# A change to a kernel

A Trainium2 kernel in raw Bass. Each change is traced through the code before it is run; then its result is given, and at the end why.

## The inputs

From the reference program:

~~~python
kernel_name = 'mk_adaln_d1_jaxref_r4_4b7ff3'
_drawn_inputs = setup_inputs
def setup_inputs(seed: int=0):
    np.random.seed(seed)
    _w = jnp.asarray
    def _L0_attn_setup():
        import jax, jax.numpy as jnp
        import numpy as np
        B, S, D = (4, 512, 256)
        key = jax.random.key(seed)
        kx, kq, kk, kv = jax.random.split(key, 4)
        bound = float(np.sqrt(6.0 / (D + D)))
        return {'x': jax.random.normal(kx, (B, S, D), dtype=jnp.float32), 'WQ': jax.random.uniform(kq, (D, D), jnp.float32, -bound, bound), 'WK': jax.random.uniform(kk, (D, D), jnp.float32, -bound, bound), 'WV': jax.random.uniform(kv, (D, D), jnp.float32, -bound, bound)}
    _L0_attn_in = _L0_attn_setup()
    def _L0_ffn_setup():
        import jax, jax.numpy as jnp
        import numpy as np
        D_MODEL = 256
        M = 64
        INNER = 16
        key = jax.random.key(seed)
        ks = jax.random.split(key, 9)
        def init(k, shape, fan_in):
            bound = 1.0 / np.sqrt(fan_in)
            return jax.random.uniform(k, shape, jnp.float32, -bound, bound)
        x = jax.random.normal(ks[0], (16, 1024, D_MODEL), dtype=jnp.float32)
        Win = init(ks[1], (D_MODEL, M), D_MODEL)
        bin_ = init(ks[2], (M,), D_MODEL)
        W1 = init(ks[3], (M, INNER), 1)
        b1 = init(ks[4], (M, INNER), 1)
        W2 = init(ks[5], (M, INNER), INNER)
        b2 = init(ks[6], (M,), INNER)
        Wout = init(ks[7], (M, D_MODEL), M)
        bout = init(ks[8], (D_MODEL,), M)
        return {'x': x, 'Win': Win, 'bin_': bin_, 'W1': W1, 'b1': b1, 'W2': W2, 'b2': b2, 'Wout': Wout, 'bout': bout}
    _L0_ffn_in = _L0_ffn_setup()
    _L0_c = _w((lambda *s: np.random.randn(*s).astype(np.float32) * 0.05)(8, 256))
    _L0_wmod = _w((lambda *s: np.random.randn(*s).astype(np.float32) * 0.05)(256, 6 * 256) * 256 ** (-0.5))
    _d = {'L0_attn_x': _L0_attn_in['x'], 'L0_attn_WQ': _L0_attn_in['WQ'], 'L0_attn_WK': _L0_attn_in['WK'], 'L0_attn_WV': _L0_attn_in['WV'], 'L0_ffn_Win': _L0_ffn_in['Win'], 'L0_ffn_bin_': _L0_ffn_in['bin_'], 'L0_ffn_W1': _L0_ffn_in['W1'], 'L0_ffn_b1': _L0_ffn_in['b1'], 'L0_ffn_W2': _L0_ffn_in['W2'], 'L0_ffn_b2': _L0_ffn_in['b2'], 'L0_ffn_Wout': _L0_ffn_in['Wout'], 'L0_ffn_bout': _L0_ffn_in['bout'], 'L0_c': _L0_c, 'L0_wmod': _L0_wmod}
    _x0 = _d['L0_attn_x']
    _d['L0_attn_x'] = jax.random.normal(jax.random.fold_in(jax.random.key(seed), 1), (8, 512, 256), dtype=_x0.dtype)
    del _x0
    return _d
def setup_inputs(seed=0):
    import zlib
    import numpy as np
    out = dict(_drawn_inputs(seed))
    spreads = {}
    factors = {'L0_ffn_Win': 3.397, 'L0_ffn_bin_': 8.0, 'L0_ffn_W1': 3.351, 'L0_ffn_bout': 3.224}
    for name, (base, spread) in spreads.items():
        noise = np.random.default_rng([zlib.crc32(name.encode()), seed]).standard_normal(out[name].shape)
        drawn = base * np.exp(spread * noise) if base else spread * noise
        out[name] = jnp.asarray(drawn.astype(out[name].dtype))
    for name, factor in factors.items():
        out[name] = (out[name] * factor).astype(out[name].dtype)
    return out
~~~

## The kernel

This version passes the check below. Parts that the changes do not touch are left out, as marked.

~~~python
import concourse.bass as bass
from concourse import mybir
from contextlib import ExitStack
def adaln_layer(nc, x, WQ, WK, WV, Win, bin_, W1, b1, W2, b2, Wout, bout, c, wmod, out):
    fp32, fp32r, bf16 = mybir.dt.float32, mybir.dt.float32r, mybir.dt.bfloat16
    ALU, ACT, AX = mybir.AluOpType, mybir.ActivationFunctionType, mybir.AxisListType
    B, S, D = x.shape
    P = 128
    NT = S // P
    KD = D // P
    M, INNER = W1.shape
    NJ = INNER // 2
    HALF = NT // 2
    SCALE = float(D) ** -0.5
    EPS = 1e-5
    GATE_MIN = 0.25
    MASKED = -1.0e38
    SA, CA, GA, SB, CB, GB = range(6)
    MIN_N = 256
    RING = 8
    ctx = ExitStack()
    with ctx:
        def sb(name, shape, dt=fp32):
            return ctx.enter_context(nc.sbuf_tensor(name, shape, dt))
        def sem(name):
            return ctx.enter_context(nc.semaphore(name))
        def f(ap):
            return ap.bitcast(fp32)
        ident = sb("ident", [P, P])
        ident_bf = sb("ident_bf", [P, P], bf16)
        mask_bf = sb("mask_bf", [P, P], bf16)
        minus_half = sb("minus_half", [P, NT])
        ones2 = sb("ones2", [2, P], fp32r)
# ... lines 34 to 42 left out
        win = sb("win", [P, KD, 2, M])
        wout = sb("wout", [P, D])
        w1c = sb("w1c", [P, NJ])
        b1c = sb("b1c", [P, NJ])
        w2c = sb("w2c", [P, NJ])
        b2c = sb("b2c", [P, 1])
        binc = sb("binc", [P, 1])
        relu_bias = sb("relu_bias", [P, NJ])
# ... lines 51 to 57 left out
        mod = sb("mod", [P, 4, KD, B])
# ... lines 59 to 68 left out
        gates = sb("gates", [P, B, 2, D])
        bout2 = sb("bout2", [2, B, D], fp32r)
        xs = sb("xs", [P, B, NT, D])
        stat = [sb(f"stat{n}", [P, NT, 6]) for n in (1, 2)]
        mv = [sb(f"mv{n}", [P, NT, 2]) for n in (1, 2)]
        veps = [sb(f"veps{n}", [P, NT]) for n in (1, 2)]
        rstd = [sb(f"rstd{n}", [P, NT]) for n in (1, 2)]
        negmean = [sb(f"negmean{n}", [P, NT]) for n in (1, 2)]
        xn = [sb(f"xn{n}", [P, NT, D]) for n in (1, 2)]
        h_full = [sb(f"h_full{n}", [P, KD, S]) for n in (1, 2)]
# ... lines 79 to 85 left out
        den = sb("den", [P, NT])
        rden = sb("rden", [P, NT])
        probs = [sb(f"probs{i}", [P, (i + 1) * P]) for i in range(NT)]
        GROUPS = [[0, 1], [2], [3]]
        pt_hi = [sb(f"pt_hi{g}", [P, sum(i + 1 for i in q), P], fp32r) for g, q in enumerate(GROUPS)]
        pt_lo = [sb(f"pt_lo{g}", [P, sum(i + 1 for i in q), P], fp32r) for g, q in enumerate(GROUPS)]
        NG = len(GROUPS)
        y = sb("y", [P, NT, D])
        ffn = sb("ffn", [P, NT, D])
        relu = [sb(f"relu{k}", [P, S]) for k in range(RING)]
        acc = sb("acc", [P, S])
        wog = sb("wog", [P, D])
        def pt_slot(i, j):
            g = next(n for n, q in enumerate(GROUPS) if i in q)
            return g, sum(k + 1 for k in GROUPS[g] if k < i) + j
        def bank(name):
            return ctx.enter_context(nc.psum_tensor(name, [P, S], fp32))
        A = [bank("A0"), bank("A1")]
        SC = [bank("B0"), bank("B1")]
        C = [bank("C0"), bank("C1")]
        E = [bank("D0"), bank("D1")]
        gate_dram = nc.dram_tensor("gate_scratch", [B, 2 * D], fp32)
        bout_dram = nc.dram_tensor("bout_scratch", [2, B, D], fp32)
# ... lines 109 to 120 left out
        aggr_d = [sem(f"aggr_d{n}") for n in (1, 2)]
        veps_d = [sem(f"veps_d{n}") for n in (1, 2)]
        rstd_p = [sem(f"rstd_p{n}") for n in (1, 2)]
        negmean_d = [sem(f"negmean_d{n}") for n in (1, 2)]
        xn_p = [sem(f"xn_p{n}") for n in (1, 2)]
        xT_pe = [sem(f"xT_pe{n}") for n in (1, 2)]
        h_full_a = [sem(f"h_full_a{n}") for n in (1, 2)]
        h_hi_a, h_lo_d = sem("h_hi_a"), sem("h_lo_d")
        t_pe, t_hi_a, t_lo_d = sem("t_pe"), sem("t_hi_a"), sem("t_lo_d")
        v_pe, v_hi_a, v_lo_d = sem("v_pe"), sem("v_hi_a"), sem("v_lo_d")
        sc_pe, max_d, exp_a = sem("sc_pe"), sem("max_d"), sem("exp_a")
        pt_pe, pt_hi_a, pt_lo_d = sem("pt_pe"), sem("pt_hi_a"), sem("pt_lo_d")
        rden_d, pv_pe, y_d, x2_p = sem("rden_d"), sem("pv_pe"), sem("y_d"), sem("x2_p")
        s_pe, relu_a, acc_d = sem("s_pe"), sem("relu_a"), sem("acc_d")
        wog_p = sem("wog_p")
        o_pe, ffn_a, fin_p, stored = sem("o_pe"), sem("ffn_a"), sem("fin_p"), sem("stored")
        block = ctx.enter_context(nc.Block())
        LAST_LAG = 3
        def steps(step):
            for i in range(-1, B + LAST_LAG):
                step(i, lambda b: 0 <= b < B)
        @block.sync
        def _(sp):
            x_v = x.rearrange("b (i p) d -> p b i d", p=P)
            out_v = out.rearrange("b (i p) d -> p b i d", p=P)
            def load(b):
                sp.dma_start(xs[:, b, :, :], x_v[:, b, :, :]).then_inc(x_in, 16)
            def store(b, h):
                sp.wait_ge(fin_p, 2 * b + h + 1)
                sp.dma_start(out_v[:, b, HALF * h:HALF * (h + 1), :],
                             xs[:, b, HALF * h:HALF * (h + 1), :]).then_inc(stored, 16)
            load(0)
            sp.dma_start(wq[:, :, :], WQ.rearrange("(k p) e -> p k e", p=P)).then_inc(wqk_in, 16)
            sp.dma_start(wk[:, :, :], WK.rearrange("(k p) e -> p k e", p=P)).then_inc(wqk_in, 16)
            sp.dma_start(wv[:, :, :], WV.rearrange("(k p) e -> p k e", p=P)).then_inc(wv_in, 16)
            for r in range(2):
                sp.dma_start(win[:, :, r, :], Win.rearrange("(k p) m -> p k m", p=P)).then_inc(win_in, 16)
            sp.wait_ge(b2_zero, 1)
            for r in range(2):
                q = slice(r * M, (r + 1) * M)
                sp.dma_start(w1c[q, :], W1[:, r * NJ:(r + 1) * NJ]).then_inc(small_in, 16)
                sp.dma_start(b1c[q, :], b1[:, r * NJ:(r + 1) * NJ]).then_inc(small_in, 16)
                sp.dma_start(w2c[q, :], W2[:, r * NJ:(r + 1) * NJ]).then_inc(small_in, 16)
                sp.dma_start(binc[q, :], bin_.rearrange("(m a) -> m a", a=1)).then_inc(small_in, 16)
                sp.dma_start(wout[q, :], Wout[:, :]).then_inc(small_in, 16)
            sp.dma_start(b2c[0:M, :], b2.rearrange("(m a) -> m a", a=1)).then_inc(small_in, 16)
            for b in (1, 2):
                sp.wait_ge(x_in, 16 * b)
                load(b)
            sp.wait_ge(gate_rows, 1)
            sp.dma_start(gate_dram[:, :], gate[:, :, :].rearrange("b n d -> b (n d)")).then_inc(gate_out, 16)
            sp.wait_ge(gate_out, 16)
            sp.dma_start(gates[:, :, :, :].rearrange("p b n d -> p (b n d)"),
                         gate_dram[:, :].rearrange("b n -> (b n)").partition_broadcast(P)).then_inc(gates_in, 16)
            sp.wait_ge(bout_steps, 3)
            sp.dma_start(bout_dram[0, :, :], f(boutg_hi[:, :])).then_inc(bout_out, 16)
            sp.dma_start(bout_dram[1, :, :], f(boutg_lo[:, :])).then_inc(bout_out, 16)
            sp.wait_ge(bout_out, 32)
            sp.dma_start(f(bout2[:, :, :]), bout_dram[:, :, :]).then_inc(bout2_in, 16)
            def step(i, live):
                if live(i + 3):
                    sp.wait_ge(x_in, 16 * (i + 3))
                    load(i + 3)
                if live(i - 3):
                    store(i - 3, 0)
                    store(i - 3, 1)
            steps(lambda i, live: step(i, live) if i >= 0 else None)
            sp.wait_ge(stored, 2 * B * 16)
        @block.gpsimd
        def _(pool):
            pool.memset(b2c[:, :], 0.0).then_inc(b2_zero, 1)
            pool.memset(ident[:, :], 0.0).then_inc(consts, 1)
            pool.memset(mask_bf[:, :], 0.0).then_inc(consts, 1)
            pool.memset(minus_half[:, :], -0.5).then_inc(consts, 1)
            pool.memset(f(ones2[:, :]), 1.0).then_inc(consts, 1)
            pool.memset(ident_bf[:, :], 0.0).then_inc(consts, 1)
            pool.wait_ge(consts, 5)
            for m in (ident, ident_bf):
                pool.affine_select(out=m[:, :], in_=m[:, :], compare_op=ALU.not_equal, fill=1.0, base=0,
                                   pattern=[[-1, P]], channel_multiplier=1).then_inc(consts, 1)
            pool.affine_select(out=mask_bf[:, :], in_=mask_bf[:, :], compare_op=ALU.is_ge, fill=MASKED, base=0,
                               pattern=[[-1, P]], channel_multiplier=1).then_inc(consts, 1)
            def rsqrt(n, b):
                pool.wait_ge(veps_d[n], b + 1)
                if first(b):
                    pool.wait_ge(xn_p[n], NT * b)
                pool.tensor_tensor(rstd[n][:, :], veps[n][:, :], minus_half[:, :], ALU.pow).then_inc(rstd_p[n], 1)
            def normalise(n, b):
                pool.wait_ge(negmean_d[n], b + 1)
                pool.wait_ge(rstd_p[n], b + 1)
                if first(b):
                    pool.wait_ge(xT_pe[n], KD * b)
                for i in range(NT):
                    pool.tensor_scalar(xn[n][:, i, :], xs[:, b, i, :], negmean[n][:, i:i + 1], rstd[n][:, i:i + 1],
                                       ALU.add, ALU.mult).then_inc(xn_p[n], 1)
            def first(b):
                return not (isinstance(b, int) and b == 0)
            def gate_wout(b):
                if not first(b):
                    pool.wait_ge(small_in, 11 * 16)
                    pool.wait_ge(gates_in, 16)
                if first(b):
                    pool.wait_ge(o_pe, 2 * b)
                pool.tensor_tensor(wog[:, :], wout[:, :], gates[:, b, 1, :], ALU.mult).then_inc(wog_p, 1)
            def add_attention(b, h):
                pool.wait_ge(y_d, NT * b + HALF * (h + 1))
                q = slice(HALF * h, HALF * (h + 1))
                pool.tensor_tensor(xs[:, b, q, :], xs[:, b, q, :], y[:, q, :], ALU.add).then_inc(x2_p, 1)
            def finish(b, h):
                pool.wait_ge(ffn_a, 2 * b + h + 1)
                q = slice(HALF * h, HALF * (h + 1))
                pool.tensor_tensor(xs[:, b, q, :], xs[:, b, q, :], ffn[:, q, :], ALU.add).then_inc(fin_p, 1)
            def start_sum(b):
                if not first(b):
                    pool.wait_ge(small_in, 11 * 16)
                pool.wait_ge(relu_a, NJ * b + 1)
                if first(b):
                    pool.wait_ge(o_pe, 2 * b)
                pool.tensor_scalar(acc[:, :], relu[0][:, :], w2c[:, 0:1], b2c[:, 0:1], ALU.mult,
                                   ALU.add).then_inc(acc_d, 1)
            def step(i, live):
                if live(i - 2):
                    add_attention(i - 2, 1)
                if live(i - 3):
                    gate_wout(i - 3)
                if live(i - 2):
                    rsqrt(1, i - 2)
                    normalise(1, i - 2)
                if live(i - 3):
                    finish(i - 3, 0)
                    finish(i - 3, 1)
                if live(i - 1):
                    add_attention(i - 1, 0)
                if live(i - 2):
                    start_sum(i - 2)
                if live(i + 1):
                    rsqrt(0, i + 1)
                    normalise(0, i + 1)
            steps(step)
        @block.scalar
        def _(act):
            act.dma_start(c_sb[:, :], c).then_inc(c_in, 16)
            wm = wmod.rearrange("(k p) (q d) -> p k q d", p=P, d=D)
            act.dma_start(wmod_sb[:, :, SA:CA + 1, :], wm[:, :, SA:CA + 1, :]).then_inc(wmod_in, 16)
            act.dma_start(wmod_sb[:, :, GA:GB + 1, :], wm[:, :, GA:GB + 1, :]).then_inc(wmod2_in, 16)
            act.dma_start(bout_sb[:, :], bout.partition_broadcast(B)).then_inc(bout_in, 16)
            act.wait_ge(cT_sb, 1)
            act.activation(cT_exp[:, :], cT[:, :], ACT.Exp, scale=-1.0).then_inc(c_exped, 1)
            for n, dst in enumerate((wqT, wkT)):
                act.wait_ge(wT_pe, n + 1)
                act.activation(dst[:, :, :], SC[n][:, :].rearrange("p (k d) -> p k d", k=KD), ACT.Copy).then_inc(wT_sb, 1)
            act.wait_ge(m_pe, 1)
            act.activation(m_hi[:, :, :], C[0][:, :].rearrange("p (k d) -> p k d", k=KD), ACT.Copy,
                           scale=SCALE).then_inc(m_hi_sb, 1)
            def modulate(n, b):
                for k in range(KD):
                    act.wait_ge(xT_pe[n], KD * b + k + 1)
                    if n == 0 and first(b) is False and k == 0:
                        act.wait_ge(mod_sb, 1)
                    if n == 1 and first(b) is False and k == 0:
                        act.wait_ge(mod_sb, 2)
                    if first(b) and k == 0:
                        act.wait_ge(h_lo_d if n == 0 else s_pe, (KD if n == 0 else 1) * b)
                    act.activation(h_full[n][:, k, :], (A, E)[n][k][:, :], ACT.Identity,
                                   bias=mod[:, 2 * n, k, b:b + 1],
                                   scale=mod[:, 2 * n + 1, k, b:b + 1]).then_inc(h_full_a[n], 1)
            def first(b):
                return not (isinstance(b, int) and b == 0)
            def round_h(b, k):
                if k == 0 and first(b):
                    act.wait_ge(sc_pe, NT * b)
                    act.wait_ge(v_pe, 2 * b)
                act.wait_ge(h_full_a[0], KD * b + k + 1)
                act.activation(h_hi[:, k, :], h_full[0][:, k, :], ACT.Copy).then_inc(h_hi_a, 1)
            def exps(b, i):
                act.wait_ge(max_d, NT * b + i + 1)
                if first(b):
                    act.wait_ge(pt_pe, NG * b)
                    act.wait_ge(rden_d, b)
                act.activation(probs[i][:, :], SC[i % 2][:, 0:(i + 1) * P], ACT.Exp, bias=negmax[:, i:i + 1],
                               accum_out=den[:, i:i + 1]).then_inc(exp_a, 1)
            def round_pt(b, g):
                n = pt_hi[g].shape[1]
                act.wait_ge(pt_pe, NG * b + g + 1)
                if first(b):
                    act.wait_ge(pv_pe, 2 * b)
                act.activation(pt_hi[g][:, :, :], C[g % 2][:, 0:n * P].rearrange("p (n q) -> p n q", q=P),
                               ACT.Copy).then_inc(pt_hi_a, 1)
            def round_t(b, m):
                act.wait_ge(t_pe, KD * b + m + 1)
                if first(b):
                    act.wait_ge(sc_pe, NT * b)
                act.activation(t_hi[:, m, :], A[m][:, :], ACT.Copy).then_inc(t_hi_a, 1)
            def round_v(b, h):
                act.wait_ge(v_pe, 2 * b + h + 1)
                if first(b):
                    act.wait_ge(pv_pe, 2 * b)
                act.activation(v_hi[:, HALF * h:HALF * (h + 1), :], A[h][:, :].rearrange("p (i d) -> p i d", d=D),
                               ACT.Copy).then_inc(v_hi_a, 1)
            def copy_ffn(b, h):
                act.wait_ge(o_pe, 2 * b + h + 1)
                if first(b):
                    act.wait_ge(fin_p, 2 * (b - 1) + h + 1)
                act.activation(ffn[:, HALF * h:HALF * (h + 1), :], E[1 - h][:, :].rearrange("p (i d) -> p i d", d=D),
                               ACT.Copy).then_inc(ffn_a, 1)
            def relus(b, j):
                if j == 0:
                    act.wait_ge(s_pe, b + 1)
                    if not first(b):
                        act.wait_ge(rbias, 2)
                n = NJ * b + j
                if first(b) or j >= RING:
                    act.wait_ge(acc_d, n - RING + 1)
                act.activation(relu[j % RING][:, :], E[0][:, :], ACT.Relu, bias=relu_bias[:, j:j + 1],
                               scale=w1c[:, j:j + 1]).then_inc(relu_a, 1)
            def step(i, live):
                if live(i - 3):
                    relus(i - 3, 4)
                if live(i - 1):
                    exps(i - 1, 0)
                if live(i - 3):
                    relus(i - 3, 5)
                if live(i - 1):
                    exps(i - 1, 1)
                    round_v(i - 1, 0)
                if live(i - 3):
                    relus(i - 3, 6)
                if live(i - 1):
                    exps(i - 1, 2)
                    round_v(i - 1, 1)
                if live(i - 3):
                    relus(i - 3, 7)
                if live(i - 1):
                    exps(i - 1, 3)
                    round_pt(i - 1, 0)
                    round_pt(i - 1, 1)
                if live(i):
                    modulate(0, i)
                if live(i - 3):
                    copy_ffn(i - 3, 0)
                    copy_ffn(i - 3, 1)
                if live(i):
                    round_h(i, 0)
                    round_h(i, 1)
                if live(i - 1):
                    round_pt(i - 1, 2)
                if live(i - 2):
                    modulate(1, i - 2)
                if live(i):
                    round_t(i, 0)
                if live(i - 2):
                    relus(i - 2, 0)
                    relus(i - 2, 1)
                if live(i):
                    round_t(i, 1)
                if live(i - 2):
                    relus(i - 2, 2)
                    relus(i - 2, 3)
            steps(step)
        @block.tensor
        def _(pe):
            def three(dst, lhs, rhs, parts, inc=None, open_=False):
                n = len(parts)
                for q, part in enumerate(parts):
                    lh, ll, rh, rl = lhs[0](part), lhs[1](part), rhs[0](part), rhs[1](part)
                    pe.matmul(dst, ll, rh, start=(q == 0), stop=False)
                    pe.matmul(dst, lh, rl, start=False, stop=False)
                    mm = pe.matmul(dst, lh, rh, start=False, stop=(q == n - 1 and not open_))
                return mm
            def first(b):
                return not (isinstance(b, int) and b == 0)
            pe.wait_ge(consts, 8)
            pe.wait_ge(c_in, 16)
            for k in range(KD):
                mm = pe.transpose(E[0][:, k * B:(k + 1) * B], c_sb[:, k * P:(k + 1) * P], ident[0:B, 0:B])
            mm.then_inc(cT_pe, 1)
            pe.wait_ge(wqk_in, 32)
            for n, w in enumerate((wq, wk)):
# ... lines 399 to 403 left out
            def make_m():
                pe.wait_ge(wT_sb, 2)
                for d in range(KD):
                    for e in range(KD):
                        mm = pe.matmul(C[0][:, d * D:(d + 1) * D], wqT[:, e, d * P:(d + 1) * P], wkT[:, e, :],
                                       start=(e == 0), stop=(e == KD - 1))
                mm.then_inc(m_pe, 1)
            def modulation(n, qs):
                if n == 1:
# ... lines 413 to 415 left out
                for q, which in enumerate(qs):
                    for k in range(KD):
                        for e in range(KD):
                            col = ((2 * n + q) * KD + k) * B
                            mm = pe.matmul(E[1][:, col:col + B], wmod_sb[:, e, which, k * P:(k + 1) * P],
                                           siluT[:, e, :], start=(e == 0), stop=(e == KD - 1))
                mm.then_inc(mod_pe, 1)
            def transpose_x(n, b):
                pe.wait_ge(xn_p[n], NT * (b + 1))
                if n == 0 and first(b):
                    pe.wait_ge(v_lo_d, 2 * b)
                if n == 1:
                    pe.wait_ge(gate_steps, 3)
                    if first(b):
                        pe.wait_ge(ffn_a, 2 * b)
                for k in range(KD):
                    for i in range(NT):
                        mm = pe.transpose((A, E)[n][k][:, i * P:(i + 1) * P], xn[n][:, i, k * P:(k + 1) * P], ident[:, :])
                    mm.then_inc(xT_pe[n], 1)
            def project_t(b, m):
                if not first(b):
                    pe.wait_ge(m_lo_sb, 1)
                pe.wait_ge(h_lo_d, KD * (b + 1))
                three(A[m][:, :],
                      [lambda k, w=w: w[:, k, m * P:(m + 1) * P] for w in (m_hi, m_lo)],
                      [lambda k, w=w: w[:, k, :] for w in (h_hi, h_lo)], range(KD)).then_inc(t_pe, 1)
            def project_v(b, h):
                if not first(b):
                    pe.wait_ge(w_lo_sb, 1)
                pe.wait_ge(t_lo_d, KD * b + h + 1)
                for n in range(HALF):
                    i = HALF * h + n
                    mm = three(A[h][:, n * D:(n + 1) * D],
                               [lambda k, w=w, i=i: w[:, k, i * P:(i + 1) * P] for w in (h_hi, h_lo)],
                               [lambda k, w=w: w[:, k, :] for w in (wv_hi, wv_lo)], range(KD))
                mm.then_inc(v_pe, 1)
            def scores(b, i):
                if i == 0:
                    pe.wait_ge(t_lo_d, KD * (b + 1))
                if first(b) or i >= 2:
                    pe.wait_ge(exp_a, NT * b + i - 1)
                width = max((i + 1) * P, MIN_N)
                dst = SC[i % 2]
                three(dst[:, 0:width],
                      [lambda k, w=w: w[:, k, i * P:(i + 1) * P] for w in (t_hi, t_lo)],
                      [lambda k, w=w: w[:, k, 0:width] for w in (h_hi, h_lo)], range(KD), open_=True)
                pe.matmul(dst[:, i * P:(i + 1) * P], ident_bf[:, :], mask_bf[:, :], start=False,
                          stop=True).then_inc(sc_pe, 1)
            def transpose_p(b, g):
                pe.wait_ge(exp_a, NT * b + GROUPS[g][-1] + 1)
                if g < 2:
                    if first(b):
                        pe.wait_ge(y_d, NT * b)
                else:
                    pe.wait_ge(pt_lo_d, NG * b + 1)
                for i in GROUPS[g]:
                    for j in range(i + 1):
                        s = pt_slot(i, j)[1]
                        mm = pe.transpose(C[g % 2][:, s * P:(s + 1) * P], probs[i][:, j * P:(j + 1) * P], ident[:, :])
                mm.then_inc(pt_pe, 1)
            def attend(b, h):
                pe.wait_ge(pt_lo_d, NG * b + 2 + h)
                pe.wait_ge(v_lo_d, 2 * b + 1 + h)
                for n in range(HALF):
                    i = HALF * h + n
                    g = pt_slot(i, 0)[0]
                    mm = three(C[1 - h][:, n * D:(n + 1) * D],
                               [lambda j, w=w: w[g][:, pt_slot(i, j)[1], :] for w in (pt_hi, pt_lo)],
                               [lambda j, w=w: w[:, j, :] for w in (v_hi, v_lo)], range(i + 1))
                mm.then_inc(pv_pe, 1)
            def hidden(b):
                if not first(b):
                    pe.wait_ge(win_in, 32)
                pe.wait_ge(h_full_a[1], KD * (b + 1))
                for k in range(KD):
                    mm = pe.matmul(E[0][:, :], win[:, k, :, :].rearrange("p r m -> p (r m)"), h_full[1][:, k, :],
                                   start=(k == 0), stop=(k == KD - 1))
                mm.then_inc(s_pe, 1)
            def output(b, h):
                if h == 0:
                    pe.wait_ge(acc_d, NJ * (b + 1))
                    pe.wait_ge(wog_p, b + 1)
                    if not first(b):
                        pe.wait_ge(bout2_in, 16)
                for n in range(HALF):
                    i = HALF * h + n
                    dst = E[1 - h][:, n * D:(n + 1) * D]
                    pe.matmul(dst, acc[:, i * P:(i + 1) * P], wog[:, :], start=True, stop=False)
                    mm = pe.matmul(dst, ones2[:, :], bout2[:, b, :], start=False, stop=True)
                mm.then_inc(o_pe, 1)
            def set_up_rest():
                pe.wait_ge(wmod2_in, 16)
                modulation(1, (SB, CB))
                modulation(2, (GA, GB))
            def gate_rows_():
                pe.wait_ge(gate_steps, 5)
                for n in range(2):
                    for k in range(KD):
                        mm = pe.transpose(C[1][0:B, n * D + k * P:n * D + (k + 1) * P],
                                          gateT[:, (n * KD + k) * B:(n * KD + k + 1) * B], ident[:, :])
                mm.then_inc(gate_pe, 1)
            def step(i, live):
                if live(i - 1):
                    scores(i - 1, 0)
                    scores(i - 1, 1)
                    project_v(i - 1, 0)
                    scores(i - 1, 2)
                    project_v(i - 1, 1)
                    scores(i - 1, 3)
                    transpose_p(i - 1, 0)
                    transpose_p(i - 1, 1)
                if live(i):
                    transpose_x(0, i)
                if not first(i):
                    set_up_rest()
                if live(i - 3):
                    output(i - 3, 0)
                    output(i - 3, 1)
                if live(i - 1):
                    transpose_p(i - 1, 2)
                    attend(i - 1, 0)
                if live(i - 2):
                    transpose_x(1, i - 2)
                if live(i):
                    project_t(i, 0)
                if not first(i):
                    gate_rows_()
                if live(i - 2):
                    hidden(i - 2)
                if live(i):
                    project_t(i, 1)
                if live(i - 1):
                    attend(i - 1, 1)
            pe.wait_ge(siluT_sb, 1)
            pe.wait_ge(wmod_in, 16)
            modulation(0, (SA, CA))
            make_m()
            def run(i, live):
                if i >= 0:
                    step(i, live)
            steps(run)
        @block.vector
        def _(dve):
            def first(b):
                return not (isinstance(b, int) and b == 0)
            def token_stats(n, b, h):
                if n == 0:
                    dve.wait_ge(x_in, 16 * (b + 1))
                else:
                    dve.wait_ge(x2_p, 2 * b + h + 1)
                if first(b):
                    dve.wait_ge(aggr_d[n], NT * b)
                for i in range(HALF * h, HALF * (h + 1)):
                    dve.bn_stats(stat[n][:, i, :], xs[:, b, i, :]).then_inc(stat_d[n], 1)
            def aggregate(n, b):
                if first(b):
                    dve.wait_ge(veps_d[n], b)
                    dve.wait_ge(negmean_d[n], b)
                for i in range(NT):
                    dve.wait_ge(stat_d[n], NT * b + i + 1)
                    dve.bn_aggr(mv[n][:, i, :], stat[n][:, i, :]).then_inc(aggr_d[n], 1)
                dve.wait_ge(aggr_d[n], NT * (b + 1))
                if first(b):
                    dve.wait_ge(rstd_p[n], b)
                dve.tensor_scalar(veps[n][:, :], mv[n][:, :, 1], EPS, None, ALU.add).then_inc(veps_d[n], 1)
                if first(b):
                    dve.wait_ge(xn_p[n], NT * b)
                dve.tensor_scalar(negmean[n][:, :], mv[n][:, :, 0], -1.0, None, ALU.mult).then_inc(negmean_d[n], 1)
# ... lines 584 to 591 left out
            def low_t(b, m):
                dve.wait_ge(t_hi_a, KD * b + m + 1)
                dve.tensor_tensor(t_lo[:, m, :], A[m][:, :], f(t_hi[:, m, :]), ALU.subtract).then_inc(t_lo_d, 1)
            def low_v(b, h):
                dve.wait_ge(v_hi_a, 2 * b + h + 1)
                q = slice(HALF * h, HALF * (h + 1))
                dve.tensor_tensor(v_lo[:, q, :], A[h][:, :].rearrange("p (i d) -> p i d", d=D), f(v_hi[:, q, :]),
                                  ALU.subtract).then_inc(v_lo_d, 1)
            def row_max(b, i):
                dve.wait_ge(sc_pe, NT * b + i + 1)
                if first(b):
                    dve.wait_ge(exp_a, NT * (b - 1) + i + 1)
                dve.tensor_reduce(negmax[:, i:i + 1], SC[i % 2][:, 0:(i + 1) * P], AX.X, ALU.max,
                                  negate=True).then_inc(max_d, 1)
            def low_pt(b, g):
                n = pt_hi[g].shape[1]
                dve.wait_ge(pt_hi_a, NG * b + g + 1)
                dve.tensor_tensor(pt_lo[g][:, :, :], C[g % 2][:, 0:n * P].rearrange("p (n q) -> p n q", q=P),
                                  f(pt_hi[g][:, :, :]), ALU.subtract).then_inc(pt_lo_d, 1)
            def recip(b):
                dve.wait_ge(exp_a, NT * (b + 1))
                if first(b):
                    dve.wait_ge(y_d, NT * b)
                dve.reciprocal(rden[:, :], den[:, :]).then_inc(rden_d, 1)
            def weigh(b, h):
                if h == 0 and first(b) is False:
                    dve.wait_ge(gates_in, 16)
                dve.wait_ge(rden_d, b + 1)
                dve.wait_ge(pv_pe, 2 * b + h + 1)
                if first(b):
                    dve.wait_ge(x2_p, 2 * b)
                for n in range(HALF):
                    i = HALF * h + n
                    dve.scalar_tensor_tensor(y[:, i, :], C[1 - h][:, n * D:(n + 1) * D], rden[:, i:i + 1],
                                             gates[:, b, 0, :], ALU.mult, ALU.mult).then_inc(y_d, 1)
            def accumulate(b, j):
                n = NJ * b + j
                dve.wait_ge(relu_a, n + 1)
                dve.wait_ge(acc_d, n)
                dve.scalar_tensor_tensor(acc[:, :], relu[j % RING][:, :], w2c[:, j:j + 1], acc[:, :],
                                         ALU.mult, ALU.add).then_inc(acc_d, 1)
            dve.wait_ge(cT_pe, 1)
            dve.tensor_copy(cT[:, :], E[0][:, 0:KD * B]).then_inc(cT_sb, 1)
            dve.wait_ge(c_exped, 1)
            dve.tensor_scalar(cT_den[:, :], cT_exp[:, :], 1.0, None, ALU.add).then_inc(c_steps, 1)
            dve.wait_ge(c_steps, 1)
            dve.reciprocal(cT_sig[:, :], cT_den[:, :]).then_inc(c_steps, 1)
            dve.wait_ge(c_steps, 2)
            dve.tensor_tensor(siluT[:, :, :].rearrange("p k b -> p (k b)"), cT[:, :], cT_sig[:, :],
                              ALU.mult).then_inc(siluT_sb, 1)
            statistics(0, 0)
            def mod_columns(n):
# ... lines 644 to 728 left out
                    accumulate(i - 2, 3)
                if live(i - 1):
                    token_stats(1, i - 1, 0)
            def run(i, live):
                if i == 2:
                    set_up_ffn()
                if i >= 0:
                    step(i, live)
            steps(run)
_IN = ["L0_attn_x", "L0_attn_WQ", "L0_attn_WK", "L0_attn_WV", "L0_ffn_Win", "L0_ffn_bin_", "L0_ffn_W1",
       "L0_ffn_b1", "L0_ffn_W2", "L0_ffn_b2", "L0_ffn_Wout", "L0_ffn_bout", "L0_c", "L0_wmod"]
def kernel(**inputs):
    import numpy as np
    import concourse.bacc as bacc
    from concourse.bass_utils import run_bass_kernel_spmd
    nc = bacc.Bacc("TRN2", target_bir_lowering=False, num_devices=1)
    arrays, args = {}, []
    for name in _IN:
        a = np.ascontiguousarray(inputs[name])
        arrays[name] = a
        args.append(nc.dram_tensor(name, a.shape, mybir.dt.from_np(a.dtype), kind="ExternalInput").ap())
    out = nc.dram_tensor("out", arrays["L0_attn_x"].shape, mybir.dt.float32, kind="ExternalOutput").ap()
    adaln_layer(nc, *args, out)
    return run_bass_kernel_spmd(nc, [arrays], core_ids=[0]).results[0]["out"]
~~~

## The check

Each version is built for the chip and then run in the instruction-level simulator with its race detector on. The run must end, and the outputs must be finite and agree with the reference within bounds. A version can fail by a data race, a semaphore race, a deadlock, NaN or inf, wrong values, a read of memory that it has not written, or a refusal by the build. The simulator fills memory that was never written with NaN and refuses most reads of bytes that still belong to an earlier tile.

## Change 1, to the kernel above

~~~diff
--- before.py
+++ after.py
@@ -17,7 +17,6 @@
     MASKED = -1.0e38
     SA, CA, GA, SB, CB, GB = range(6)
     MIN_N = 256
-    RING = 8
     ctx = ExitStack()
     with ctx:
         def sb(name, shape, dt=fp32):
@@ -92,9 +91,9 @@
         NG = len(GROUPS)
         y = sb("y", [P, NT, D])
         ffn = sb("ffn", [P, NT, D])
-        relu = [sb(f"relu{k}", [P, S]) for k in range(RING)]
-        acc = sb("acc", [P, S])
-        wog = sb("wog", [P, D])
+        relu = [sb(f"relu{k}", [P, S]) for k in range(NJ)]
+        acc = [sb(f"acc{n}", [P, S]) for n in range(2)]
+        wog = [sb(f"wog{n}", [P, D]) for n in range(2)]
         def pt_slot(i, j):
             g = next(n for n, q in enumerate(GROUPS) if i in q)
             return g, sum(k + 1 for k in GROUPS[g] if k < i) + j
@@ -134,10 +133,16 @@
         s_pe, relu_a, acc_d = sem("s_pe"), sem("relu_a"), sem("acc_d")
         wog_p = sem("wog_p")
         o_pe, ffn_a, fin_p, stored = sem("o_pe"), sem("ffn_a"), sem("fin_p"), sem("stored")
+        end_stat, end_aggr, end_var = sem("end_stat"), sem("end_aggr"), sem("end_var")
+        end_rstd, end_xn, end_xT = sem("end_rstd"), sem("end_xn"), sem("end_xT")
+        end_h, end_s, end_relu = sem("end_h"), sem("end_s"), sem("end_relu")
+        end_acc = [sem(f"end_acc{h}") for h in range(2)]
+        end_o, end_fin, end_stored = sem("end_o"), sem("end_fin"), sem("end_stored")
         block = ctx.enter_context(nc.Block())
-        LAST_LAG = 3
+        def expand_bank(b, k):
+            return (A if b == B - 2 else E)[k]
         def steps(step):
-            for i in range(-1, B + LAST_LAG):
+            for i in range(-1, B):
                 step(i, lambda b: 0 <= b < B)
         @block.sync
         def _(sp):
@@ -185,7 +190,14 @@
                     store(i - 3, 0)
                     store(i - 3, 1)
             steps(lambda i, live: step(i, live) if i >= 0 else None)
-            sp.wait_ge(stored, 2 * B * 16)
+            for b in (B - 3, B - 2):
+                store(b, 0)
+                store(b, 1)
+            for i in range(NT):
+                sp.wait_ge(end_fin, i + 1)
+                sp.dma_start(out_v[:, B - 1, i, :], xs[:, B - 1, i, :]).then_inc(end_stored, 16)
+            sp.wait_ge(stored, 2 * (B - 1) * 16)
+            sp.wait_ge(end_stored, NT * 16)
         @block.gpsimd
         def _(pool):
             pool.memset(b2c[:, :], 0.0).then_inc(b2_zero, 1)
@@ -219,9 +231,9 @@
                 if not first(b):
                     pool.wait_ge(small_in, 11 * 16)
                     pool.wait_ge(gates_in, 16)
-                if first(b):
-                    pool.wait_ge(o_pe, 2 * b)
-                pool.tensor_tensor(wog[:, :], wout[:, :], gates[:, b, 1, :], ALU.mult).then_inc(wog_p, 1)
+                if b >= 2:
+                    pool.wait_ge(o_pe, 2 * (b - 1))
+                pool.tensor_tensor(wog[b % 2][:, :], wout[:, :], gates[:, b, 1, :], ALU.mult).then_inc(wog_p, 1)
             def add_attention(b, h):
                 pool.wait_ge(y_d, NT * b + HALF * (h + 1))
                 q = slice(HALF * h, HALF * (h + 1))
@@ -234,9 +246,9 @@
                 if not first(b):
                     pool.wait_ge(small_in, 11 * 16)
                 pool.wait_ge(relu_a, NJ * b + 1)
-                if first(b):
-                    pool.wait_ge(o_pe, 2 * b)
-                pool.tensor_scalar(acc[:, :], relu[0][:, :], w2c[:, 0:1], b2c[:, 0:1], ALU.mult,
+                if b >= 2:
+                    pool.wait_ge(o_pe, 2 * (b - 1))
+                pool.tensor_scalar(acc[b % 2][:, :], relu[0][:, :], w2c[:, 0:1], b2c[:, 0:1], ALU.mult,
                                    ALU.add).then_inc(acc_d, 1)
             def step(i, live):
                 if live(i - 2):
@@ -257,6 +269,42 @@
                     rsqrt(0, i + 1)
                     normalise(0, i + 1)
             steps(step)
+            def end_normalise(h):
+                pool.wait_ge(end_var, 2 * (h + 1))
+                q = slice(HALF * h, HALF * (h + 1))
+                if h == 0:
+                    pool.wait_ge(xn_p[1], NT * (B - 1))
+                pool.tensor_tensor(rstd[1][:, q], veps[1][:, q], minus_half[:, q], ALU.pow).then_inc(end_rstd, 1)
+                pool.wait_ge(end_rstd, h + 1)
+                if h == 0:
+                    pool.wait_ge(xT_pe[1], KD * (B - 1))
+                for i in range(HALF * h, HALF * (h + 1)):
+                    pool.tensor_scalar(xn[1][:, i, :], xs[:, B - 1, i, :], negmean[1][:, i:i + 1], rstd[1][:, i:i + 1],
+                                       ALU.add, ALU.mult).then_inc(end_xn, 1)
+            def end_start_sum(h):
+                pool.wait_ge(end_relu, NJ * h + 1)
+                if h == 0:
+                    pool.wait_ge(o_pe, 2 * (B - 2))
+                q = slice(HALF * P * h, HALF * P * (h + 1))
+                pool.tensor_scalar(acc[(B - 1) % 2][:, q], relu[0][:, q], w2c[:, 0:1], b2c[:, 0:1], ALU.mult,
+                                   ALU.add).then_inc(end_acc[h], 1)
+            add_attention(B - 2, 1)
+            gate_wout(B - 3)
+            rsqrt(1, B - 2)
+            normalise(1, B - 2)
+            gate_wout(B - 2)
+            add_attention(B - 1, 0)
+            start_sum(B - 2)
+            end_normalise(0)
+            add_attention(B - 1, 1)
+            end_normalise(1)
+            finish(B - 3, 0)
+            finish(B - 3, 1)
+            end_start_sum(0)
+            gate_wout(B - 1)
+            finish(B - 2, 0)
+            end_start_sum(1)
+            finish(B - 2, 1)
         @block.scalar
         def _(act):
             act.dma_start(c_sb[:, :], c).then_inc(c_in, 16)
@@ -281,7 +329,7 @@
                         act.wait_ge(mod_sb, 2)
                     if first(b) and k == 0:
                         act.wait_ge(h_lo_d if n == 0 else s_pe, (KD if n == 0 else 1) * b)
-                    act.activation(h_full[n][:, k, :], (A, E)[n][k][:, :], ACT.Identity,
+                    act.activation(h_full[n][:, k, :], (A[k] if n == 0 else expand_bank(b, k))[:, :], ACT.Identity,
                                    bias=mod[:, 2 * n, k, b:b + 1],
                                    scale=mod[:, 2 * n + 1, k, b:b + 1]).then_inc(h_full_a[n], 1)
             def first(b):
@@ -321,17 +369,16 @@
                 act.wait_ge(o_pe, 2 * b + h + 1)
                 if first(b):
                     act.wait_ge(fin_p, 2 * (b - 1) + h + 1)
-                act.activation(ffn[:, HALF * h:HALF * (h + 1), :], E[1 - h][:, :].rearrange("p (i d) -> p i d", d=D),
+                act.activation(ffn[:, HALF * h:HALF * (h + 1), :], expand_bank(b, 1 - h)[:, :].rearrange("p (i d) -> p i d", d=D),
                                ACT.Copy).then_inc(ffn_a, 1)
             def relus(b, j):
                 if j == 0:
                     act.wait_ge(s_pe, b + 1)
                     if not first(b):
                         act.wait_ge(rbias, 2)
-                n = NJ * b + j
-                if first(b) or j >= RING:
-                    act.wait_ge(acc_d, n - RING + 1)
-                act.activation(relu[j % RING][:, :], E[0][:, :], ACT.Relu, bias=relu_bias[:, j:j + 1],
+                if first(b):
+                    act.wait_ge(acc_d, NJ * (b - 1) + j + 1)
+                act.activation(relu[j][:, :], expand_bank(b, 0)[:, :], ACT.Relu, bias=relu_bias[:, j:j + 1],
                                scale=w1c[:, j:j + 1]).then_inc(relu_a, 1)
             def step(i, live):
                 if live(i - 3):
@@ -377,6 +424,46 @@
                     relus(i - 2, 2)
                     relus(i - 2, 3)
             steps(step)
+            def end_modulate(h):
+                act.wait_ge(end_xT, h + 1)
+                if h == 0:
+                    act.wait_ge(s_pe, B - 1)
+                for k in range(KD):
+                    act.activation(h_full[1][:, k, HALF * P * h:HALF * P * (h + 1)],
+                                   C[1 - h][:, k * HALF * P:(k + 1) * HALF * P], ACT.Identity,
+                                   bias=mod[:, 2, k, B - 1:B], scale=mod[:, 3, k, B - 1:B]).then_inc(end_h, 1)
+            def end_relus(h, units):
+                act.wait_ge(end_s, h + 1)
+                q = slice(HALF * P * h, HALF * P * (h + 1))
+                for j in units:
+                    if h == 0:
+                        act.wait_ge(acc_d, NJ * (B - 2) + j + 1)
+                    act.activation(relu[j][:, q], SC[h][:, 0:HALF * P], ACT.Relu, bias=relu_bias[:, j:j + 1],
+                                   scale=w1c[:, j:j + 1]).then_inc(end_relu, 1)
+            for i in range(NT):
+                relus(B - 3, NT + i)
+                exps(B - 1, i)
+                if i > 0 and i < 3:
+                    round_v(B - 1, i - 1)
+            round_pt(B - 1, 0)
+            round_pt(B - 1, 1)
+            modulate(1, B - 2)
+            round_pt(B - 1, 2)
+            for j in range(5):
+                relus(B - 2, j)
+            copy_ffn(B - 3, 0)
+            end_modulate(0)
+            relus(B - 2, 5)
+            copy_ffn(B - 3, 1)
+            end_relus(0, range(0, 2))
+            relus(B - 2, 6)
+            end_modulate(1)
+            relus(B - 2, 7)
+            end_relus(0, range(2, NJ))
+            copy_ffn(B - 2, 0)
+            end_relus(1, range(0, 4))
+            copy_ffn(B - 2, 1)
+            end_relus(1, range(4, NJ))
         @block.tensor
         def _(pe):
             def three(dst, lhs, rhs, parts, inc=None, open_=False):
@@ -426,11 +513,13 @@
                     pe.wait_ge(v_lo_d, 2 * b)
                 if n == 1:
                     pe.wait_ge(gate_steps, 3)
-                    if first(b):
+                    if b == B - 2:
+                        pe.wait_ge(v_lo_d, 2 * B)
+                    elif first(b):
                         pe.wait_ge(ffn_a, 2 * b)
                 for k in range(KD):
                     for i in range(NT):
-                        mm = pe.transpose((A, E)[n][k][:, i * P:(i + 1) * P], xn[n][:, i, k * P:(k + 1) * P], ident[:, :])
+                        mm = pe.transpose((A[k] if n == 0 else expand_bank(b, k))[:, i * P:(i + 1) * P], xn[n][:, i, k * P:(k + 1) * P], ident[:, :])
                     mm.then_inc(xT_pe[n], 1)
             def project_t(b, m):
                 if not first(b):
@@ -488,7 +577,7 @@
                     pe.wait_ge(win_in, 32)
                 pe.wait_ge(h_full_a[1], KD * (b + 1))
                 for k in range(KD):
-                    mm = pe.matmul(E[0][:, :], win[:, k, :, :].rearrange("p r m -> p (r m)"), h_full[1][:, k, :],
+                    mm = pe.matmul(expand_bank(b, 0)[:, :], win[:, k, :, :].rearrange("p r m -> p (r m)"), h_full[1][:, k, :],
                                    start=(k == 0), stop=(k == KD - 1))
                 mm.then_inc(s_pe, 1)
             def output(b, h):
@@ -499,8 +588,8 @@
                         pe.wait_ge(bout2_in, 16)
                 for n in range(HALF):
                     i = HALF * h + n
-                    dst = E[1 - h][:, n * D:(n + 1) * D]
-                    pe.matmul(dst, acc[:, i * P:(i + 1) * P], wog[:, :], start=True, stop=False)
+                    dst = expand_bank(b, 1 - h)[:, n * D:(n + 1) * D]
+                    pe.matmul(dst, acc[b % 2][:, i * P:(i + 1) * P], wog[b % 2][:, :], start=True, stop=False)
                     mm = pe.matmul(dst, ones2[:, :], bout2[:, b, :], start=False, stop=True)
                 mm.then_inc(o_pe, 1)
             def set_up_rest():
@@ -554,6 +643,53 @@
                 if i >= 0:
                     step(i, live)
             steps(run)
+            def end_transpose_x(h):
+                pe.wait_ge(end_xn, HALF * (h + 1))
+                pe.wait_ge(y_d, NT * (B - 1) + HALF * (h + 1))
+                for k in range(KD):
+                    for n in range(HALF):
+                        at = (k * HALF + n) * P
+                        mm = pe.transpose(C[1 - h][:, at:at + P], xn[1][:, HALF * h + n, k * P:(k + 1) * P], ident[:, :])
+                mm.then_inc(end_xT, 1)
+            def end_hidden(h):
+                pe.wait_ge(exp_a, NT * B)
+                pe.wait_ge(end_h, KD * (h + 1))
+                for k in range(KD):
+                    mm = pe.matmul(SC[h][:, 0:HALF * P], win[:, k, :, :].rearrange("p r m -> p (r m)"),
+                                   h_full[1][:, k, HALF * P * h:HALF * P * (h + 1)], start=(k == 0), stop=(k == KD - 1))
+                mm.then_inc(end_s, 1)
+            def end_output(h):
+                pe.wait_ge(end_acc[h], NJ)
+                pe.wait_ge(wog_p, B)
+                pe.wait_ge(ffn_a, 2 * (B - 2))
+                for n in range(HALF):
+                    i = HALF * h + n
+                    dst = (E, C)[h][n][:, 0:D]
+                    pe.matmul(dst, acc[(B - 1) % 2][:, i * P:(i + 1) * P], wog[(B - 1) % 2][:, :], start=True, stop=False)
+                    pe.matmul(dst, ones2[:, :], bout2[:, B - 1, :], start=False, stop=True).then_inc(end_o, 1)
+            scores(B - 1, 0)
+            scores(B - 1, 1)
+            project_v(B - 1, 0)
+            scores(B - 1, 2)
+            project_v(B - 1, 1)
+            scores(B - 1, 3)
+            transpose_p(B - 1, 0)
+            transpose_p(B - 1, 1)
+            transpose_x(1, B - 2)
+            transpose_p(B - 1, 2)
+            attend(B - 1, 0)
+            hidden(B - 2)
+            attend(B - 1, 1)
+            output(B - 3, 0)
+            end_transpose_x(0)
+            output(B - 3, 1)
+            end_hidden(0)
+            end_transpose_x(1)
+            end_hidden(1)
+            output(B - 2, 0)
+            output(B - 2, 1)
+            end_output(0)
+            end_output(1)
         @block.vector
         def _(dve):
             def first(b):
@@ -628,7 +764,7 @@
                 n = NJ * b + j
                 dve.wait_ge(relu_a, n + 1)
                 dve.wait_ge(acc_d, n)
-                dve.scalar_tensor_tensor(acc[:, :], relu[j % RING][:, :], w2c[:, j:j + 1], acc[:, :],
+                dve.scalar_tensor_tensor(acc[b % 2][:, :], relu[j][:, :], w2c[:, j:j + 1], acc[b % 2][:, :],
                                          ALU.mult, ALU.add).then_inc(acc_d, 1)
             dve.wait_ge(cT_pe, 1)
             dve.tensor_copy(cT[:, :], E[0][:, 0:KD * B]).then_inc(cT_sb, 1)
@@ -735,6 +871,73 @@
                 if i >= 0:
                     step(i, live)
             steps(run)
+            def end_aggregate(h):
+                dve.wait_ge(x2_p, 2 * (B - 1) + h + 1)
+                if h == 0:
+                    dve.wait_ge(aggr_d[1], NT * (B - 1))
+                q = slice(HALF * h, HALF * (h + 1))
+                for i in range(HALF * h, HALF * (h + 1)):
+                    dve.bn_stats(stat[1][:, i, :], xs[:, B - 1, i, :]).then_inc(end_stat, 1)
+                if h == 0:
+                    dve.wait_ge(veps_d[1], B - 1)
+                    dve.wait_ge(negmean_d[1], B - 1)
+                for i in range(HALF * h, HALF * (h + 1)):
+                    dve.wait_ge(end_stat, i + 1)
+                    dve.bn_aggr(mv[1][:, i, :], stat[1][:, i, :]).then_inc(end_aggr, 1)
+                dve.wait_ge(end_aggr, HALF * (h + 1))
+                if h == 0:
+                    dve.wait_ge(xn_p[1], NT * (B - 1))
+                dve.tensor_scalar(veps[1][:, q], mv[1][:, q, 1], EPS, None, ALU.add).then_inc(end_var, 1)
+                dve.tensor_scalar(negmean[1][:, q], mv[1][:, q, 0], -1.0, None, ALU.mult).then_inc(end_var, 1)
+            def end_accumulate(h, j):
+                q = slice(HALF * P * h, HALF * P * (h + 1))
+                a = acc[(B - 1) % 2][:, q]
+                dve.wait_ge(end_relu, NJ * h + j + 1)
+                dve.wait_ge(end_acc[h], j)
+                dve.scalar_tensor_tensor(a, relu[j][:, q], w2c[:, j:j + 1], a, ALU.mult, ALU.add).then_inc(end_acc[h], 1)
+            def end_finish(i):
+                h, n = i // HALF, i % HALF
+                dve.wait_ge(end_o, i + 1)
+                dve.tensor_tensor(xs[:, B - 1, i, :], (E, C)[h][n][:, 0:D], xs[:, B - 1, i, :],
+                                  ALU.add).then_inc(end_fin, 1)
+            weigh(B - 2, 1)
+            row_max(B - 1, 0)
+            row_max(B - 1, 1)
+            accumulate(B - 3, 4)
+            token_stats(1, B - 2, 1)
+            low_v(B - 1, 0)
+            row_max(B - 1, 2)
+            aggregate(1, B - 2)
+            accumulate(B - 3, 5)
+            low_v(B - 1, 1)
+            row_max(B - 1, 3)
+            accumulate(B - 3, 6)
+            recip(B - 1)
+            low_pt(B - 1, 0)
+            low_pt(B - 1, 1)
+            accumulate(B - 3, 7)
+            weigh(B - 1, 0)
+            low_pt(B - 1, 2)
+            end_aggregate(0)
+            for j in range(1, 4):
+                accumulate(B - 2, j)
+            weigh(B - 1, 1)
+            accumulate(B - 2, 4)
+            end_aggregate(1)
+            for j in range(5, NJ):
+                accumulate(B - 2, j)
+            for j in range(1, NJ):
+                end_accumulate(0, j)
+            for j in range(1, 3):
+                end_accumulate(1, j)
+            end_finish(0)
+            for j in range(3, 6):
+                end_accumulate(1, j)
+            end_finish(1)
+            for j in range(6, NJ):
+                end_accumulate(1, j)
+            end_finish(2)
+            end_finish(3)
 _IN = ["L0_attn_x", "L0_attn_WQ", "L0_attn_WK", "L0_attn_WV", "L0_ffn_Win", "L0_ffn_bin_", "L0_ffn_W1",
        "L0_ffn_b1", "L0_ffn_W2", "L0_ffn_b2", "L0_ffn_Wout", "L0_ffn_bout", "L0_c", "L0_wmod"]
 def kernel(**inputs):
~~~

### Trace

1. The hunks, with B=8, NT=4, KD=2, NJ=8, HALF=2, NG=3:
- `RING` is removed; `relu` keeps 8 buffers; `acc` and `wog` become pairs.
- 14 `end_*` semaphores; `expand_bank` gives `A` for b=6, else `E`; `steps` ends at i=7.
- SP: stores of batches 5 and 6, then batch 7 tile by tile on `end_fin`.
- Pool: `gate_wout` and `start_sum` wait `o_pe >= 2*(b-1)`; a hand-written tail.
- ACT: `modulate`, `copy_ffn`, `relus` use `expand_bank`; the tail reads `C` and `SC`.
- PE: `transpose_x`, `hidden`, `output` use `expand_bank`; the tail writes `C`, `SC`, `E`.
- DVE: `accumulate` uses `acc[b % 2]`; a tail with `end_aggregate`, `end_accumulate`, `end_finish`.

2. The DVE `step` is mostly left out; its printed end shows `accumulate(i - 2, 3)` and `token_stats(1, i - 1, 0)`. At i=7 these are (5,3) and (6,0), and the tail resumes with `accumulate(B - 3, 4)` and `token_stats(1, B - 2, 1)`.

3. Stores. The loop stores batches 0 to 4 and the tail 5 and 6: 14 DMAs, `stored` 224 = `2 * (B - 1) * 16`. Four `end_stored` DMAs give 64. Both totals match their waits.

4. Are the weaker `o_pe` waits enough for the pairs? Slot b%2 was last read by `output(b-2)`, which ends at `o_pe` = 2(b-1). For b=0 and 1 the write is the first; b=2 waits 2; b=6 waits 10; `gate_wout(7)` and `end_start_sum(0)` wait 12, the end of `output(5)`, the last reader of slot 1. The `relus` wait `NJ * (b - 1) + j + 1` equals the old `n - RING + 1`.

5. Can `start_sum(b)` raise `acc_d` before batch b-1 has finished counting? The old wait `o_pe >= 2 * b` excluded that. In the loop, `relu_a >= NJ*b+1` comes from `relus(b, 0)`, which ACT issues after `copy_ffn(b-1, 1)` waited `o_pe >= 2b`, so batches 1 to 5 stay ordered. In the tail `relus(6, 0)` precedes `copy_ffn(5, 0)`, so that chain is gone. Increment 48 belongs to `accumulate(5, 7)` and 49 to `start_sum(6)`; `output(5, 0)` and `relus(6, 7)` wait for 48.

6. Another chain exists. Pool issues `add_attention(B - 1, 0)` with `y_d >= 30` before `start_sum(B - 2)`. Those increments come from the two instructions of `weigh(B - 1, 0)`, placed directly after `accumulate(B - 3, 7)` on DVE. The Trainium skill, "PSUM — Partial Sum Buffer", calls the VectorE queue strict FIFO. "VectorE: DVE Perf Modes" warns that the drain is no visibility fence for the next op, and states that one intervening DVE op removes the stale read. Count 30 is raised by the second op after the accumulate, so it comes after the accumulate's own increment. By that queue order increment 48 precedes 49; on DVE the link is one engine's order and no explicit wait, which makes it the thinnest in the change.

7. Bank `A` for batch 6. `transpose_x(1, 6)` waits `v_lo_d >= 16`, which is `low_v(7, 1)`, itself behind `v_hi_a`; these are the last attention reads of `A`. `hidden(6)` writes `A[0]` after `h_full_a[1] >= 14`. `output(6, 0)` waits `acc_d >= 56` (7 batches × 8), implying `relu_a >= 56`, so the reads of `A[0]` are over before `output(6, 1)`. `copy_ffn(6, 0)` reads `A[1]` while PE writes `A[0]`.

8. Bank `E`. `output(5, 0)` waits `acc_d >= 48`, past `relus(5, 7)`. `end_output` waits `ffn_a >= 12`, both copies of batch 5, then writes `E[0]` and `E[1]` at columns 0:256, each group opened with `start=True`. `end_finish(0)` reads `E[0]` on `end_o >= 1` while PE is in `E[1]`: separate banks.

9. Banks `C` and `SC`. `end_transpose_x(0)` writes `C[1]` after `y_d >= 30`, and h=1 writes `C[0]` after `y_d >= 32`: the `weigh` reads of those banks. Columns `at` = 0, 128, 256, 384 put k=0 in 0:256 and k=1 in 256:512, as `end_modulate` reads them. `end_hidden` waits `exp_a >= 32` before touching `SC[h]`. `end_output(1)` rewrites `C[0]` and `C[1]` after PE waited `end_h >= 4` in `end_hidden(1)`. No two engines share a bank.

10. Norm buffers for batch 7. `stat[1]` waits `aggr_d[1] >= 28`; `mv[1]` waits `veps_d[1]` and `negmean_d[1] >= 7`; `veps`, `negmean` and `rstd` wait `xn_p[1] >= 28`, which follows `rsqrt(1, 6)` through `rstd_p`. `end_var >= 2` and `>= 4` cover both writes of each half. `end_rstd` guards the Pool read-after-write, `xT_pe[1] >= 14` frees `xn[1]`, and `s_pe >= 7` frees `h_full[1]`.

11. Sum for batch 7. `end_relus(0, ·)` overwrites `relu[j]` after `acc_d >= 49 + j`, the batch-6 reader of unit j; h=1 follows ACT's wait for 56. `end_relu` counts 1 to 8 for h=0 and 9 to 16 for h=1, matching `NJ * h + j + 1`. `end_acc[h]` goes 1 (Pool), then 2 to 8 (DVE), and PE waits 8; `wog_p` reaches 8. `end_finish` has one PSUM input, which is legal on VectorE, and its write to `xs` follows Pool's read through `end_xn`, PE and `end_o`.

12. Is there a cycle? `attend(7, 1)` needs `pt_lo_d >= 24` from `low_pt(7, 2)`, which follows `weigh(7, 0)` on `pv_pe >= 15`, given earlier by PE. `end_transpose_x(0)` needs Pool past `start_sum(6)`, which needs `hidden(6)`, earlier on PE. `end_transpose_x(1)` needs `end_aggregate(1)`, after `accumulate(6, 4)`, whose relu ACT issues before `end_modulate(0)`. `end_relus(0, range(2, NJ))` needs `acc_d >= 56`, and `relus(6, 7)` precedes it. `copy_ffn(6, h)` needs `fin_p` 11 and 12 from `finish(5, h)`, whose own waits are for `ffn_a` 11 and 12 and which follow `end_normalise(1)` on Pool, and so `end_aggregate(1)` on DVE. `end_start_sum(1)` follows `finish(6, 0)` on `ffn_a >= 13`, raised before `end_relus(1, ·)`. Every wait has an earlier producer.

13. Space. SBUF grows by 3 KiB per partition, PSUM stays at eight banks, and 14 semaphores are added against the 256 on the core, of which some are reserved.

14. Weighing. No fault is certain on any schedule: counts match, banks are handed over by waits, and no cycle appears. The riskiest new access is the `acc_d` increment of `start_sum(B - 2)`, closed by `pool.wait_ge(y_d, NT * b + HALF * (h + 1))` in `add_attention(B - 1, 0)` together with `accumulate(B - 3, 7)` standing before `weigh(B - 1, 0)`. Should that order not count, a semaphore race on `acc_d >= 48` would be met first. The version is expected to pass.

Verdict before the run: it passes the check (chance of passing: 70 in 100).

### Result

The version passed the check.

## Why change 1 passed

A near version failed with a data race:

~~~text
PsumBankConflict: PSUM bank conflict (core 0): DVE READ(D1) and the earlier PE WRITE(D1) both use PSUM bank 7, partitions 0-31, and nothing orders them: the earlier instruction is PE instruction #1079 and engine DVE is only synchronized with PE instructions through #1078.
Prior Instruction I-2322 :  PE Matmult out=[dt.float32@D1_set+256:[[512, 128], [1, 256]]] in=[dt.float32@wog1_set:[[256, 128], [1, 256]], dt.float32@acc1_set+128:[[512, 128], [1, 128]]] start_tensor_calc=True stop_tensor_calc=False tile_size=(128, 128) tile_position=(0, 0) 
[cut]
~~~

From that version to this one:

~~~diff
--- before.py
+++ after.py
@@ -665,5 +665,5 @@
                 for n in range(HALF):
                     i = HALF * h + n
-                    dst = E[1 - h][:, n * D:(n + 1) * D]
+                    dst = (E, C)[h][n][:, 0:D]
                     pe.matmul(dst, acc[(B - 1) % 2][:, i * P:(i + 1) * P], wog[(B - 1) % 2][:, :], start=True, stop=False)
                     pe.matmul(dst, ones2[:, :], bout2[:, B - 1, :], start=False, stop=True).then_inc(end_o, 1)
@@ -899,5 +899,5 @@
                 h, n = i // HALF, i % HALF
                 dve.wait_ge(end_o, i + 1)
-                dve.tensor_tensor(xs[:, B - 1, i, :], E[1 - h][:, n * D:(n + 1) * D], xs[:, B - 1, i, :],
+                dve.tensor_tensor(xs[:, B - 1, i, :], (E, C)[h][n][:, 0:D], xs[:, B - 1, i, :],
                                   ALU.add).then_inc(end_fin, 1)
             weigh(B - 2, 1)
~~~

The easiest place to break was the hand-over of batch 7's output from PE to DVE. `end_output` raises `end_o` once per tile, and `end_finish(i)` waits only `end_o >= i + 1`, so DVE can read tile 0 while PE writes tile 1, and tile 2 while PE writes tile 3. The rule is in the Trainium skill, "PSUM — Partial Sum Buffer": two engines in one bank and quadrant collide even on disjoint columns, so the guard goes by bank. The line `dst = (E, C)[h][n][:, 0:D]` gives the four tiles four banks: `E[0]`, `E[1]`, `C[0]`, `C[1]`.

The near version used `E[1 - h][:, n * D:(n + 1) * D]`, placing tiles 0 and 1 in `E[1]`, named D1. The message shows that pair: a PE write at `D1_set+256` from `acc1_set+128` with `wog1_set` (tile 1 of batch 7), against a DVE read of D1 synchronized only through #1078, the instruction just before that write. The read is `end_finish(0)`: it waits only `end_o >= 1`, while `end_finish(1)` waits `end_o >= 2`, which covers the write. Message and skill page agree.

The same packing stands in `output(b, h)` of the passing kernel; there `o_pe` rises once, after both tiles, and `copy_ffn` waits for it. Reuse of the four banks is closed by `ffn_a >= 12` for `E` and by `end_h >= 4` in `end_hidden(1)` for `C`.

On a chip. No chip run of this version is shown, and a pass in the simulator leaves that open.

The trace in hindsight. Steps 8 and 9 decided it: `end_finish(0)` reads `E[0]` while PE writes `E[1]`, and `C` is reused after `end_h >= 4`. Step 14 named the `acc_d` order as riskiest; the near version broke at the banks instead.

Step 2 stands: its values (5,3) and (6,0) recount correctly, though it rests on a mostly left-out DVE `step`. Step 13 says "14 semaphores": 9 + 2 + 3 = 14, and 2 KiB + 1 KiB = 3 KiB, both right.

The result settles step 6's doubt for the checker: no semaphore race on `acc_d >= 48`. The check ran in the simulator only.

To carry over. When a change makes the PE completion semaphore finer, per tile instead of per bank, check that the tile being read and every tile that PE can be writing meanwhile lie in different PSUM banks or quadrants; disjoint columns of one bank and quadrant still collide.
